# A change to a kernel

A Trainium2 kernel in Tile for eight cores. Each change is traced through the code before it is run; then its result is given, and at the end why.

## The inputs

From the reference program:

~~~python
kernel_name = 'mk_macaron_d1_jaxref_r8_a635c9'
~~~

The reference program's inputs, by name, type and shape, before any split over the cores:

~~~text
L0_attn_x: bfloat16 [4, 512, 128]
L0_attn_W_qkv: bfloat16 [128, 384]
L0_attn_b_qkv: bfloat16 [384]
L0_attn_W_proj: bfloat16 [128, 128]
L0_attn_b_proj: bfloat16 [128]
L0_ffn_Wqkv: bfloat16 [6, 128, 3072]
L0_ffn_q_scale: bfloat16 [6, 64]
L0_ffn_k_scale: bfloat16 [6, 64]
L0_ffn_Wo: bfloat16 [6, 1024, 128]
L0_ffn_ln_g: bfloat16 [6, 128]
L0_ffn_ln_b: bfloat16 [6, 128]
L0_ffn_W1: bfloat16 [6, 128, 682]
L0_ffn_b1: bfloat16 [6, 682]
L0_ffn_W2: bfloat16 [6, 341, 128]
L0_ffn_b2: bfloat16 [6, 128]
~~~

## The kernel

This version passes the check below. Parts that the changes do not touch are left out, as marked.

~~~python
import math
from contextlib import ExitStack
import ml_dtypes
import numpy as np
import concourse.bass as bass
from concourse import mybir
from concourse.libnrt import PhysicalAddress
from concourse.kernels.custom_comms.subchip_allgather import plan
F32 = mybir.dt.float32
BF16 = mybir.dt.bfloat16
ACT = mybir.ActivationFunctionType
ALU = mybir.AluOpType
DEPTH = 6
NEG = -1e30
T = 256
# ... lines 16 to 18 left out
VP, FP, TP = "o", "o", "o"
# ... lines 20 to 22 left out
def _bf(a):
    return np.ascontiguousarray(a).astype(ml_dtypes.bfloat16)
def _consts():
    p = np.arange(128)
    c = {}
    c["ident"] = np.eye(128)
    c["cmat"] = np.eye(128) - 1.0 / 128
    c["jmat"] = np.full((128, 128), 1.0 / 128)
    c["jblk"] = (p[:, None] // 32 == p[None, :] // 32).astype(float)
    slopes = np.array([2.0 ** (-0.5 * (h + 1)) for h in range(16)]) * math.sqrt(8.0)
    d0 = np.minimum(p[:, None] - p[None, :], 0)
    c["dtab"] = (slopes[None, :, None] * d0[:, None, :]).reshape(128, 16 * 128)
    kaug = np.zeros((128, 4, 256))
    qaug = np.zeros((128, 256))
    j = np.arange(256)
    tl, isb = j % 128, (j >= 128).astype(float)
    for r in range(4):
        for row, sel in ((8, isb), (10, isb), (12, 1 - isb), (14, isb)):
            qaug[32 * r + row] = -tl * sel
            qaug[32 * r + row + 1] = sel
# ... lines 43 to 48 stand in the diff
    q1 = np.arange(128)[None, :]
    qh = np.arange(32)[None, :]
    diag = np.where((pp <= q1) & (q1 <= pp + 32), 0.0, NEG)
    prev = np.where((pp < 32) & (qh <= pp), 0.0, NEG)
    c["mask"] = np.concatenate([diag, prev], axis=1)
    par = []
    for odd in range(2):
        m = np.concatenate([diag, prev if odd else np.full((128, 32), NEG)], axis=1)
# ... lines 57 to 67 left out
        par.append(np.concatenate([m, ko.reshape(128, 1024)], axis=1))
    return c, np.concatenate(par, axis=0)
def _rot():
    half = np.arange(0, 64, 2, dtype=np.float32)
    inv_freq = (1.0 / 10000.0 ** (half / 64)).astype(np.float32)
    t = np.arange(512, dtype=np.float32)
    fr = (t[:, None] * inv_freq[None, :]).astype(np.float32)
    bs = (half + 0.4 * 64) / (1.4 * 64)
    sc = bs[None, :].astype(np.float64) ** ((t - 256) / 16)[:, None]
# ... lines 77 to 79 left out
    return np.ascontiguousarray(tabs.reshape(256, 4 * T)).astype(np.float32)
class Sched:
# ... lines 82 to 84 left out
    def boost(self, eng, nm):
        b = self.SENDB if eng == "PL" and nm[0] == "h" else 0.0
        if nm[0] == "n":
            return 1000.0
        if nm[0] in "af" and nm[1].isdigit():
# ... lines 90 to 99 left out
    def op(self, eng, dur, fn, reads=(), writes=(), alloc=(), tab=None, mode="f", after=(), low=0.0, at=0.0):
        k = len(self.ops)
        deps = {}
        for nm in reads:
            d = self.last[nm]
            for q in d:
                deps[q] = max(deps.get(q, 0.0), self.lat(self.ops[q]["eng"], eng))
        for nm, lat in after:
            for q in self.last.get(nm, ()):
                deps[q] = max(deps.get(q, 0.0), lat)
        banks = set()
        for nm in list(reads) + list(writes):
            if nm in self.refs:
                banks.add(nm)
        for nm, tag in alloc:
            self.refs[nm] = dict(tag=tag, n=0, bank=None)
            banks.add(nm)
        for nm in banks:
            self.refs[nm]["n"] += 1
        self.ops.append(dict(t=at, eng=eng, dur=dur, fn=fn, deps=deps, alloc=list(alloc), banks=banks, tab=tab, mode=mode, low=low, boost=self.boost(eng, (list(writes) + [a[0] for a in alloc] + [""])[0]), nm=(list(writes) + [a[0] for a in alloc] + [""])[0]))
        for nm in writes:
            self.last[nm] = [k]
        for nm, tag in alloc:
            if nm not in writes:
                self.last[nm] = [k]
        return k
# ... lines 126 to 131 left out
    def run(self, banks):
# ... lines 133 to 143 left out
        mode, tab = "f", "L"
# ... lines 145 to 148 left out
        order = []
        while rdy:
# ... lines 151 to 185 left out
            if o["tab"] and o["tab"] != tab:
                tab = o["tab"]
# ... lines 188 to 234 left out
def _plain_consts():
# ... lines 236 to 238 left out
    mask = np.stack([np.where(kk < 32, NEG, base), base, base, base], axis=1)
# ... lines 240 to 252 left out
    return _bf(np.concatenate(mats, axis=1)), np.ascontiguousarray(f32)
def _plain(tc, nc, ins, outs):
    V, A, G, PE, D = nc.vector, nc.scalar, nc.gpsimd, nc.tensor, nc.sync
    with ExitStack() as es:
        cp = es.enter_context(tc.sbuf_pool(name="pconst", bufs=1))
# ... lines 258 to 263 left out
        ident, cmat, jmat, blk = (mats[:, i, :] for i in range(4))
        mask = tb[:, 0:640].rearrange("p (b k) -> p b k", b=4)
# ... lines 266 to 268 left out
        def mm(out, lhsT, rhs, start=True, stop=True):
            PE.matmul(out, lhsT, rhs, start=start, stop=stop, skip_group_check=True)
# ... lines 271 to 280 left out
        xb, sq, lv, rs, xn = sb("pxb", [128, 512], BF16), sb("psq", [128, 512], BF16), sb("plv", [128, 512]), sb("prs", [128, 512]), sb("pxn", [128, 512])
# ... lines 282 to 293 left out
        gl, u = sb("pgl", [128, 512], BF16), sb("pu", [128, 512], BF16)
        wag, wpj = sb("pwag", [128, 384], BF16), sb("pwpj", [128, 128], BF16)
        bq, bqf, bp, bpf = sb("pbq", [8, 48], BF16), sb("pbqf", [8, 48]), sb("pbp", [128, 1], BF16), sb("pbpf", [128, 1])
        bv, onerow = sb("pbv", [1, 128], BF16), sb("ponerow", [1, 128], BF16)
        V.memset(onerow[:], 1.0)
        bb, gs, ge, gp = sb("pbb", [128, 512]), sb("pgs", [128, 512]), sb("pge", [128, 512]), sb("pgp", [128, 512], BF16)
        gm = sb("pgm", [128, 2])
        qg, kg, vg = sb("pqg", [8, 512], BF16), sb("pkg", [8, 512], BF16), sb("pvg", [128, 4, 128], BF16)
# ... lines 302 to 316 left out
        def heads(l, hp):
# ... lines 318 to 341 left out
            for h in range(2):
                pr = slice(64 * h, 64 * h + 64)
# ... lines 344 to 371 left out
        def layer(l):
# ... lines 373 to 380 left out
            for i in range(6):
                n = (128, 128, 85)[i % 3]
                off = 341 * (i // 3) + 128 * (i % 3)
# ... lines 384 to 398 left out
            for i in range(3):
                n, off = (128, 128, 85)[i], 128 * i
# ... lines 401 to 444 left out
        D.dma_start(out=bq[:], in_=ins["L0_attn_b_qkv"][:].rearrange("(h d) -> d h", d=8))
        D.dma_start(out=bv[:], in_=ins["L0_attn_b_qkv"][256:384].rearrange("(o n) -> o n", o=1))
        D.dma_start(out=bp[:], in_=ins["L0_attn_b_proj"][:].rearrange("(n o) -> n o", o=1))
        V.tensor_copy(bqf[:], bq[:])
        V.tensor_copy(bpf[:], bp[:])
        with tc.For_i(0, 4, 1) as b:
            D.dma_start(out=xt[:], in_=ins["L0_attn_x"][bass.ds(b, 1)].rearrange("o (k p) c -> p (o k) c", p=128))
# ... lines 452 to 457 left out
            D.dma_start(out=outs[0][bass.ds(b, 1)].rearrange("o (k p) c -> p (o k) c", p=128), in_=osb[:])
def kernel(tc, ins, outs):
    nc = tc.nc
    with ExitStack() as es:
        cp = es.enter_context(tc.sbuf_pool(name="const", bufs=1))
        wk = es.enter_context(tc.sbuf_pool(name="work", bufs=2))
        ps = es.enter_context(tc.psum_pool(name="psum", bufs=1))
        unsafe = _build(tc, nc, ins, outs, cp, wk, ps)
    with tc.If(unsafe > 0):
        _plain(tc, nc, ins, outs)
def _build(tc, nc, ins, outs, cp, wk, ps):
    V, A, G, PE = nc.vector, nc.scalar, nc.gpsimd, nc.tensor
    POOL = mybir.EngineType.Pool
    B = 128
    banks = {t: [ps.tile([128, 512], F32, name=f"{t}{i}")[:] for i in range(c)] for t, c in CAP}
    bufs = dict(sq=4, lns=3, rn=4, xh=4, aa=3, bb=3, pt=4, om=4)
    for nm, c in bufs.items():
        banks["b." + nm] = [None] * c
    S = Sched()
    S.load = lambda tab: A.preload_act_table_set(LNEXP if tab == "L" else GELU)
    def mm(out, lhsT, rhs, start=True, stop=True):
        PE.matmul(out, lhsT, rhs, start=start, stop=stop, skip_group_check=True)
    def pe(cols):
        return cols * 0.00051 + 0.003
    def act(cols, psum=True, bias=False):
        return (cols + (61 if psum else 112) + 112 * bias) / 1200.0
    def stt(cols):
        return dve(cols) + 0.06
# ... lines 486 to 492 stand in the diff
        o += cst[k].shape[1]
    early, late = offs["kaug"][0], offs["dtab"][0]
    call = np.concatenate([cst[k] for k in order], axis=1)
    cdram = nc.inline_tensor(_bf(call), name="consts")
    rdram = nc.inline_tensor(_rot(), name="rot")
    pdram = nc.inline_tensor(_bf(par), name="par")
    csb = cp.tile([128, early], BF16, name="csb")
    csb2 = cp.tile([128, late - early], BF16, name="csb2")
    psb = cp.tile([128, 160], BF16, name="psb")
    rot = cp.tile([128, 4, T], F32, name="rot")
    pid = nc.sync.partition_id()
    x_in = ins["L0_attn_x"].rearrange("b (s q p) c -> b s q p c", s=2, q=2)
    xtm = cp.tile([128, 2, 128], BF16, name="xtm")
    for st in range(2):
        nc.sync.dma_start(out=xtm[:, st, :], in_=x_in[bass.ds(nc.s_assert_within(pid >> 1, 0, 3, skip_runtime_bounds_check_because="pid is below 8"), 1), st, bass.ds(pid & 1, 1)].rearrange("b q p c -> (b q p) c"))
    nc.scalar.dma_start(out=csb[:], in_=cdram[:, 0:early])
    xno = cp.tile([128, T], BF16, name="xno")
# ... lines 510 to 512 left out
    def C(k):
        off, n = offs[k]
        return csb[:, off:off + n] if off < early else csb2[:, off - early:off - early + n]
    ident, cmat, jmat, jblk = C("ident"), C("cmat"), C("jmat"), C("jblk")
    kaug = C("kaug").rearrange("p (g c) -> p g c", g=4)
    qaug = C("qaug")
    msk = [psb[:].rearrange("p (o c) -> p o c", o=1).to_broadcast([128, 2, 160]), C("mask").rearrange("p (o c) -> p o c", o=1).to_broadcast([128, 2, 160])]
# ... lines 520 to 528 left out
    for b in range(2):
        v = cp.tile([128, 16, 65], BF16, name=f"v{b}")
        G.memset(v[:, :, 64:65], 1.0)
        vt.append(v)
    wraw, wv, wo, w2, w1r = [], [], [], [], []
    def load(l):
        t = wk.tile([128, 2048], BF16, name="wraw", tag="wraw", bufs=2)
        nc.sync.dma_start(out=t[:], in_=ins["L0_ffn_Wqkv"][l][:, 0:2048])
        wraw.append(t)
        if l == 0:
            nc.sync.dma_start(out=rot[:], in_=rdram[bass.ds((pid & 1) * 128, 128), :].rearrange("p (a t) -> p a t", a=4))
        t = cp.tile([128, 1024], BF16, name=f"wv{l}")
        nc.sync.dma_start(out=t[:], in_=ins["L0_ffn_Wqkv"][l][:, 2048:3072])
        wv.append(t)
        if l == 0:
            nc.sync.dma_start(out=psb[:], in_=pdram[bass.ds((pid & 1) * 128, 128), 0:160])
# ... lines 545 to 552 stand in the diff
        nc.sync.dma_start(out=t[0:85, 2, :], in_=ins["L0_ffn_W2"][l][256:341, :])
        w2.append(t)
    rows = cp.tile([6, 3, 128], BF16, name="rows")
    for i, k in enumerate(["L0_ffn_ln_g", "L0_ffn_ln_b", "L0_ffn_b2"]):
        nc.scalar.dma_start(out=rows[:, i, :], in_=ins[k][:, :])
    srow = cp.tile([6, 2, 64], BF16, name="srow")
    nc.scalar.dma_start(out=srow[:, 0, :], in_=ins["L0_ffn_q_scale"][:, :])
    nc.scalar.dma_start(out=srow[:, 1, :], in_=ins["L0_ffn_k_scale"][:, :])
    b1all = cp.tile([6, 682], BF16, name="b1all")
    nc.scalar.dma_start(out=b1all[:], in_=ins["L0_ffn_b1"][:, :])
# ... lines 563 to 567 left out
    tabs, b1t, w1g, wqk = {}, {}, {}, {}
    MC = [(0, 128), (128, 128), (256, 85)]
    A.preload_act_table_set(LNEXP)
    t0 = banks["o"][0]
    vps = t0[:, 0:18].rearrange("p (a l) -> p a l", a=3)
    for i in range(3):
        mm(vps[:, i, :], rows[0:6, i, :], ident[0:6, 0:6])
    vec = cp.tile([128, 3, 6], F32, name="vec")
    V.tensor_copy(vec[:], vps)
    lnb = cp.tile([128, 6], BF16, name="lnb")
    V.tensor_copy(lnb[:], vps[:, 1, :])
# ... lines 579 to 582 left out
    for i in range(4):
        mm(sps[:, i, :], srep[0:6, i].rearrange("l r f -> l (r f)"), ident[0:6, 0:6])
    svec = cp.tile([128, 4, 6], F32, name="svec")
    V.tensor_scalar(svec[:], sps, 4096.0, None, ALU.mult)
    snv = cp.tile([128, 4, 6], F32, name="snv")
    V.tensor_scalar(snv[:], sps, -4096.0, None, ALU.mult)
    S.warm = lambda bank, n: mm(bank[:, 0:n], ident, csb[:, 0:n])
    rk, rv, rx, rm = {}, {}, {}, {}
    z0, zs = [], []
    for st in range(2):
        for i in range(DEPTH):
            rx[i, st] = cp.tile([128, 1], F32, name=f"rx{i}_{st}")
            rm[i, st] = cp.tile([128, 1], F32, name=f"rm{i}_{st}")
            rv[i, st] = cp.tile([32, 16 * 65], BF16, name=f"rv{i}_{st}")
            zero = [] if st else [rx[i, st], rm[i, st], rv[i, st]]
            for g in range(4):
                rk[i, st, g] = cp.tile([128, 64 + 96], BF16, name=f"rk{i}_{st}_{g}")
                zero.append(rk[i, st, g])
# ... lines 601 to 606 stand in the diff
        for s in range(2):
            def f(s=s):
                src = wraw[l][:].rearrange("k (m r s f) -> k m r s f", r=4, s=2, f=32)
                dst = wp_[:].rearrange("k z g s r f -> k (z g) s r f")
# ... lines 611 to 633 stand in the diff
        first = (call, l) == (0, 0)
        names = []
        for z in range(2):
            for kind in range(2):
                for s in range(2):
                    def f(z=z, kind=kind, s=s):
                        src = rot[:, 2 * z + kind, :].rearrange("p (a t) -> p a t", a=2)
                        sc = (svec if kind == 0 or s == 0 else snv)[:, 2 * z + s, l:l + 1]
                        (V if first else G).tensor_scalar(tb[:, kind, :, s, z, :], src, sc, None, ALU.mult)
                    nm = f"tab{call}.{l}.{z}{kind}{s}"
                    names.append(nm)
                    S.op("DVE" if first else "PL", 0.263 if first else 0.9, f, at=4.0 if first else 0.0, writes=[nm], after=[(a, 0.1) for a in after], low=40 * (l > 0 or call > 0))
        S.join(f"tab{call}.{l}", names)
    def neighbours(me, st):
        return (st == 0 or me.rank == 0), (st == 1 or me.rank == 1)
    def send_next(cc, sem, st, dsts, src):
        for arm in tc.SwitchCoreId([POOL], n=128):
            me = plan(2, 0)[arm.pa.phys]
            if neighbours(me, st)[0]:
                w = me.writes[1 - me.rank]
                pa = PhysicalAddress.from_phys(w.dst)
                dst = dsts[st if me.rank == 0 else 1]
                cc.remote_dma(dst, src, remote_sem=cc.sems[sem + (0 if me.rank == 0 and st == 0 else 1)], pid=pa.pnc, routing_id=pa.rid, dma_engine_mask=w.engines)
# ... lines 657 to 663 left out
    def swap_pair(cc, sem, dst, src):
        for arm in tc.SwitchCoreId([POOL], n=128):
            me = plan(2, 0)[arm.pa.phys]
            w = me.writes[1 - me.rank]
            pa = PhysicalAddress.from_phys(w.dst)
            cc.remote_dma(dst, src, remote_sem=cc.sems[sem], pid=pa.pnc, routing_id=pa.rid, dma_engine_mask=w.engines)
            cc.wait_inc(cc.sems[sem], 8, acquire=[dst])
# ... lines 671 to 675 left out
    def msg(cc, call, l, i, st, dsts, src, reads, key):
        S.op("PL", 0.35, lambda: send_next(cc, semof(call, l, i), st, dsts, src()), reads=reads, writes=[f"{key}.{st}"])
# ... lines 678 to 680 left out
    def newx():
        return wk.tile([128, B], F32, name="x", tag="x", bufs=8)
# ... lines 683 to 689 left out
        S.op("DVE", 0.069, lambda: V.tensor_copy(box["xs"][64:128, 0:1], h[64:128, :]), reads=[k + "xs0"], writes=[k + "xs2"], after=halo(hkey, st))
        S.join(k + "xs", [k + "xs0", k + "xs1", k + "xs2"])
        return box
    def ln(k, rd, get, n=B):
        box = {}
        S.op("PE", pe(n), lambda: mm(S(k + "y")[:, 0:n], cmat, get()), reads=rd, writes=[k + "y"], alloc=[(k + "y", TP)])
        def f1():
# ... lines 697 to 700 left out
        def f2():
# ... lines 702 to 709 left out
    def attn_layer(cc, call, l, st, xin):
# ... lines 711 to 713 left out
        W = {}
# ... lines 715 to 717 left out
            def f():
                d, sr = vt[st][:, 8 * hf:8 * hf + 8, 0:64], S(k + f"V{hf}").rearrange("p (h d) -> p h d", h=8)
                if hf:
                    A.copy(d, sr)
                else:
                    V.tensor_copy(d, sr)
            S.op("ACT" if hf else "DVE", act(512) if hf else dve(512), f, reads=[k + f"V{hf}"], writes=[k + f"v{hf}"])
        def scores(gp, h):
            ks = k + f"{gp}{h}."
            def f():
                t = [S(ks + f"S{i}")[:, 0:320].rearrange("p (g c) -> p g c", g=2) for i in range(2)]
                for i in range(2):
                    mm(t[i], ident, msk[st], True, False)
                for a in range(2):
                    g, qk = gp + a, W[gp + a, "qk"]
                    for s in range(2):
                        for hb in range(2):
                            for i in range(2):
                                pr = slice(32 * (2 * h + i), 32 * (2 * h + i) + 32)
                                if hb == 0:
                                    mm(t[i][:, a, 0:128], qk[pr, s, 1, :], qk[pr, s, 0, :], False, s == 1)
                                else:
                                    mm(t[i][:, a, 128:160], rk[l, st, g][pr, 32 * s:32 * s + 128], qk[pr, s, 0, 0:32], False, s == 1)
            S.op("PE", 2 * pe(320) + 4 * pe(160) + 0.11, f, reads=[k + f"{gp}.qk", k + f"{gp + 1}.qk"], writes=[ks + "S0", ks + "S1"],
                 alloc=[(ks + f"S{i}", "o") for i in range(2)], mode="r", after=halo(kh + f"k{gp}", st) + halo(kh + f"k{gp + 1}", st))
            for i in range(2):
                def f(i=i):
                    if i == 0:
                        W[gp, h, "pt"] = wk.tile([128, 2, 2, 160], BF16, name="pt", tag="pt", bufs=bufs["pt"])
                    A.activation(W[gp, h, "pt"][:, i].rearrange("p g c -> p (g c)"), S(ks + f"S{i}")[:, 0:320], ACT.Exp, scale=8.0)
                S.op("ACT", act(320), f, reads=[ks + f"S{i}"] + ([ks + "pt0"] if i else []), writes=[ks + f"pt{i}"], tab="L", alloc=[] if i else [(ks + "pt0", "b.pt")])
        def pvs(g):
            kg = k + f"{g}."
            gp, ga = g & 2, g & 1
            def f(g=g, kg=kg):
                ot = S(kg + "O")[:, 0:260].rearrange("p (r d) -> p r d", r=4)
                vh = rv[l, st][:].rearrange("p (h d) -> p h d", h=16)
                pt = [W[gp, r // 2, "pt"][:, r % 2, ga] for r in range(4)]
                for r in range(4):
                    mm(ot[:, r, :], pt[r][:, 0:128], vt[st][:, 4 * g + r, :], r == 0, False)
                for r in range(4):
                    mm(ot[0:32, r, :], pt[r][0:32, 128:160], vh[:, 4 * g + r, :], False, True)
            S.op("PE", 8 * pe(65) + 0.11, f, reads=[k + f"{gp}{h}.pt{i}" for h in range(2) for i in range(2)] + [k + "v"], writes=[kg + "O"], alloc=[(kg + "O", "o")], mode="c",
                 after=halo(kh + "v", st))
            def f(g=g, kg=kg):
                c0 = 16 * (12 * call + 2 * l + st) + 4 * g
                W[g, "rd"] = recips[:, c0:c0 + 4].rearrange("p (r o) -> p r o", o=1)
                V.reciprocal(W[g, "rd"], S(kg + "O")[:, 0:260].rearrange("p (r d) -> p r d", r=4)[:, :, 64:65])
            S.op("DVE", 0.09, f, reads=[kg + "O"], writes=[kg + "rd"])
            recips_of.append(kg + "rd")
            def f(g=g, kg=kg):
                ot = S(kg + "O")[:, 0:260].rearrange("p (r d) -> p r d", r=4)
                W[g, "om"] = wk.tile([128, 4, 64], BF16, name="om", tag="om", bufs=bufs["om"])
                V.tensor_tensor(W[g, "om"][:], ot[:, :, 0:64], W[g, "rd"].to_broadcast([128, 4, 64]), ALU.mult)
            S.op("DVE", dve(256), f, reads=[kg + "O", kg + "rd"], writes=[kg + "om"], alloc=[(kg + "om", "b.om")])
            def f(g=g, kg=kg):
                t = S(kg + "O")[:, 384:512].bitcast(BF16).rearrange("p (i t) -> p i t", i=2)
                for i in range(2):
                    PE.transpose(t[:, i, :], W[g, "om"][:, 2 * i:2 * i + 2, :].rearrange("p r d -> p (r d)"), ident)
            S.op("PE", 2 * pe(B), f, reads=[kg + "om", kg + "O"], writes=[kg + "T"])
            def f(g=g, kg=kg):
                W[g, "oT"] = wk.tile([128, 2, B], BF16, name="oT", tag="oT", bufs=8)
                V.tensor_copy(W[g, "oT"][:], S(kg + "O")[:, 384:512].bitcast(BF16).rearrange("p (i t) -> p i t", i=2))
            S.op("DVE", dve(256, 2), f, reads=[kg + "T", kg + "O"], writes=[kg + "oT"])
        for g in range(4):
            kg = k + f"{g}."
            def f(g=g, kg=kg):
                t = S(kg + "P").rearrange("p (s z t) -> p s z t", z=2, s=2)
                for z in range(2):
                    for s in range(2):
                        mm(t[:, s, z, :], wqk[l][:, z, g, s].rearrange("k r f -> k (r f)"), bx["xs"][:])
            S.op("PE", 4 * pe(B), f, reads=[k + "xs", f"wqk{l}"], writes=[kg + "P"], alloc=[(kg + "P", "p")])
            def f(g=g, kg=kg):
                W[g, "sq"] = wk.tile([128, 2, 2, B], BF16, name="sq", tag="sq", bufs=bufs["sq"])
                A.activation(W[g, "sq"][:].rearrange("p s z t -> p (s z t)"), S(kg + "P"), ACT.Square)
            S.op("ACT", act(512), f, reads=[kg + "P"], writes=[kg + "sq"], alloc=[(kg + "sq", "b.sq")])
            def f(g=g, kg=kg):
                for s in range(2):
                    mm(S(kg + "J")[:, 0:256], jblk, W[g, "sq"][:, s].rearrange("p z t -> p (z t)"), s == 0, s == 1)
            S.op("PE", 2 * pe(256), f, reads=[kg + "sq"], writes=[kg + "J"], alloc=[(kg + "J", "o")])
            def f(g=g, kg=kg):
                W[g, "ln"] = wk.tile([128, 256], F32, name="lns", tag="lns", bufs=bufs["lns"])
                A.activation(W[g, "ln"][:], S(kg + "J")[:, 0:256], ACT.Ln, scale=float(2.0 ** 24), bias=tinyb[:])
            S.op("ACT", act(256, True, True), f, reads=[kg + "J"], writes=[kg + "ln"], tab="L", alloc=[(kg + "ln", "b.lns")])
            def f(g=g, kg=kg):
                W[g, "rn"] = wk.tile([128, 1, 2 * B], BF16, name="rn", tag="rn", bufs=bufs["rn"])
                A.activation(W[g, "rn"][:, 0, :], W[g, "ln"][:], ACT.Exp, scale=-0.5)
            S.op("ACT", act(256, False), f, reads=[kg + "ln"], writes=[kg + "rn"], tab="L", alloc=[(kg + "rn", "b.rn")])
            def f(g=g, kg=kg):
                W[g, "xh"] = wk.tile([128, 2, 2, B], BF16, name="xh", tag="xh", bufs=bufs["xh"])
                t = S(kg + "P").rearrange("p (s c) -> p s c", s=2)
                V.scalar_tensor_tensor(W[g, "xh"][:].rearrange("p s z t -> p s (z t)"), W[g, "rn"][:].to_broadcast([128, 2, 2 * B]), 1e12 / 4096, t, ALU.min, ALU.mult)
            S.op("DVE", dve(512), f, reads=[kg + "P", kg + "rn"], writes=[kg + "xh"], alloc=[(kg + "xh", "b.xh")])
            for kind in range(2):
                def f(g=g, kind=kind):
                    W[g, kind] = wk.tile([128, 2, 2, B], BF16, name="ab"[kind] * 2, tag="ab"[kind] * 2, bufs=bufs["aa"])
                    V.tensor_tensor(W[g, kind][:], W[g, "xh"][:], tabs[call, l][:, kind, st], ALU.mult)
# ... lines 815 to 823 stand in the diff
            S.op("PL", 0.18, f, reads=[kg + "qk"], writes=[kg + "khs"])
            msg(cc, call, l, g, st, [rk[l, 0, g][:, 0:64], rk[l, 1, g][:, 0:64]], lambda g=g: W[g, "khs"][:].rearrange("p s t -> p (s t)"),
                [kg + "khs"], kh + f"k{g}")
            if g == 0:
                vproj(0)
                vproj(1)
                S.join(k + "v", [k + "v0", k + "v1"])
                msg(cc, call, l, 4, st, [rv[l, 0][0:32, :], rv[l, 1][0:32, :]], lambda: vt[st][96:128].rearrange("p h d -> p (h d)"),
# ... lines 832 to 837 left out
        def f():
            for i in range(8):
                mm(S(k + "y")[:, 0:B], wo[l][:, i, :], W[i // 2, "oT"][:, i % 2, :], i == 0, i == 7)
        S.op("PE", 8 * pe(B), f, reads=[k + f"{g}.oT" for g in range(4)], writes=[k + "y"], alloc=[(k + "y", TP)])
        xm = k + "xm"
        def f():
            xt[xm] = newx()
            V.tensor_tensor(xt[xm][:], S(k + "y")[:, 0:B], xt[xin][:], ALU.add)
        S.op("DVE", dve(B), f, reads=[k + "y", xin], writes=[xm])
        msg(cc, call, l, 5, st, [rm[l, 0][64:128, :], rm[l, 1][64:128, :]], lambda: xt[xm][64:128, B - 1:B], [xm], kh + "m")
        return xm
    def ffn_layer(cc, call, l, st, xin):
        k = f"f{call}.{l}.{st}."
        bx = shifted(k, st, xin, rm[l, st], f"h{call}.{l}.m")
        bl = ln(k, [k + "xs"], lambda: bx["xs"][:])
        W = {}
        def f():
            W["xn"] = wk.tile([128, B], BF16, name="xn", tag="xn", bufs=3)
# ... lines 856 to 878 stand in the diff
                mm(S(k + "G")[:, 384:512], w2[l][0:n, i, :], W["u"][0:n, i, :], i == 0, i == 2)
        S.op("PE", 3 * pe(B), f, reads=[k + "u", k + "G"], writes=[k + "z"])
        xo = k + "xo"
        def f():
            xt[xo] = newx()
            V.scalar_tensor_tensor(xt[xo][:], S(k + "G")[:, 384:512], vec[:, 2, l:l + 1], xt[xin][:], ALU.add, ALU.add)
        S.op("DVE", stt(B), f, reads=[k + "z", k + "G", xin], writes=[xo])
        return xo
    X = [cp.tile([128, B], F32, name=f"X{st}") for st in range(2)]
    def macaron_ffn(cc, call, Xn):
        items = []
        for l in range(DEPTH):
            for i, bufs in [(6, rx), (4, rv), (5, rm)]:
                sl = slice(0, 32) if i == 4 else slice(64, 128)
                items.append((semof(call, l, i), [bufs[l, 0][sl, :], bufs[l, 1][sl, :]]))
            for g in range(4):
                items.append((semof(call, l, g), [rk[l, 0, g][:, 0:64], rk[l, 1, g][:, 0:64]]))
        S.op("PL", 2.0, lambda: recv_all(cc, items), reads=Xn, writes=[f"recv{call}"])
        cur = []
        for st in range(2):
            k = f"n{call}.{st}."
            box = {}
            def f(st=st, box=box):
                box["xb"] = wk.tile([128, B], BF16, name="xb", tag="xb")
                V.tensor_copy(box["xb"][:], X[st][:])
            S.op("DVE", 0.135, f, reads=[Xn[st]], writes=[k + "xb"])
            bl = ln(k, [k + "xb"], lambda box=box: box["xb"][:])
            def f(k=k, bl=bl):
                xt[k + "x"] = newx()
                V.tensor_tensor(xt[k + "x"][:], S(k + "y")[:, 0:B], bl["rs"][:], ALU.mult)
            S.op("DVE", dve(B), f, reads=[k + "y", k + "rs"], writes=[k + "x"])
            cur.append(k + "x")
        for l in range(DEPTH):
            for st in range(2):
                msg(cc, call, l, 6, st, [rx[l, 0][64:128, :], rx[l, 1][64:128, :]], lambda nm=cur[st]: xt[nm][64:128, B - 1:B], [cur[st], f"recv{call}"], f"h{call}.{l}.x")
            if call == 0:
                def f(l=l):
                    if l + 1 < DEPTH:
                        load(l + 1)
                    else:
                        nc.sync.dma_start(out=wag[:], in_=ins["L0_attn_W_qkv"][:, :])
                        nc.sync.dma_start(out=wpj[:], in_=ins["L0_attn_W_proj"][:, :])
                        nc.sync.dma_start(out=bag[:], in_=ins["L0_attn_b_qkv"][:].rearrange("(o n) -> o n", o=1))
                        nc.sync.dma_start(out=bpj[:], in_=ins["L0_attn_b_proj"][:].rearrange("(o n) -> o n", o=1))
                        nc.sync.dma_start(out=csb2[:], in_=cdram[:, early:late])
                S.op("PL", 0.0, f, reads=[cur[0]], writes=[f"load{l + 1}"])
                if l + 1 < DEPTH:
                    S.last[f"wready{l + 1}"] = S.last[f"load{l + 1}"]
            mids = [attn_layer(cc, call, l, st, cur[st]) for st in range(2)]
            if call == 0 and l + 1 < DEPTH:
                S.pending = l + 1
                prep_after(l + 1)
            if call == 0 or l + 1 < DEPTH:
                nl = (call, l + 1) if l + 1 < DEPTH else (1, 0)
                mktabs(*nl, after=[f"a{call}.{l}.0.0.m0"] + ([f"a{call}.{l - 1}.1.{g}.m{i}" for g in range(4) for i in range(2)] if l else [f"a0.{DEPTH - 1}.1.{g}.m{i}" for g in range(4) for i in range(2)] if call else []))
            cur = [ffn_layer(cc, call, l, st, mids[st]) for st in range(2)]
        out = []
        for st in range(2):
            nm = f"X{call}.{st}"
            S.op("DVE", dve(B), lambda st=st, c=cur[st]: V.scalar_tensor_tensor(X[st][:], xt[c][:], 0.5, X[st][:], ALU.mult, ALU.add), reads=[cur[st], Xn[st]], writes=[nm])
# ... lines 939 to 941 left out
        n0 = len(S.ops)
        prep(l)
        d = S.last[f"load{l}"][0]
        for q in range(n0, len(S.ops)):
            if not S.ops[q]["deps"]:
                S.ops[q]["deps"][d] = 12.0
    def global_attn(cc, Xn):
        dt_, ko_, wp_, br_, kg_, qg_ = {}, {}, {}, {}, {}, {}
# ... lines 950 to 957 stand in the diff
            br_["t"] = wk.tile([1, 2, 16, 32], BF16, name="brow", bufs=1)
# ... lines 959 to 964 stand in the diff
            for z in range(2):
                for g in range(4):
                    mm(bp[:, 4 * z + g:4 * z + g + 1], br_["t"][0:1, z, 4 * g:4 * g + 4, :].rearrange("k h d -> k (h d)"), one[0:1, :])
            mm(bp[:, 8:9], bpj[0:1, :], one[0:1, :])
        S.op("PE", 0.5, f, reads=["gset"], writes=["gbp"], alloc=[("gbp", "o")])
        S.op("DVE", 0.08, lambda: V.tensor_copy(gb[:], S("gbp")[:, 0:9]), reads=["gbp"], writes=["gb"])
        xnk = cp.tile([128, T], BF16, name="xnk")
        for st in range(2):
            k = f"g{st}."
            box = {}
            def f(st=st, box=box):
                box["xb"] = wk.tile([128, B], BF16, name="xb", tag="xb")
                V.tensor_copy(box["xb"][:], X[st][:])
            S.op("DVE", 0.135, f, reads=[Xn[st]], writes=[k + "xb"])
            bl = ln(k, [k + "xb"], lambda box=box: box["xb"][:])
            S.op("DVE", dve(B), lambda st=st, k=k, bl=bl: V.tensor_tensor(xnk[:, B * st:B * st + B], S(k + "y")[:, 0:B], bl["rs"][:], ALU.mult), reads=[k + "y", k + "rs"], writes=[k + "xn"])
        S.join("xnk", ["g0.xn", "g1.xn"])
        S.op("PL", 0.4, lambda: swap_pair(cc, nsem - 2, xno[:], xnk[:]), reads=["xnk"], writes=["xsw"])
        S.op("PL", 0.0, lambda: None, after=[("xsw", 5.0)], writes=["xno"])
        xns = [xnk, xno]
        xr = ["xnk", "xno"]
        vg = cp.tile([128, 4, 16, 9], BF16, name="vg")
# ... lines 987 to 993 stand in the diff
                 reads=[xr[w], "gset"], writes=[nm], alloc=[(nm, "p")])
# ... lines 995 to 1004 stand in the diff
                mm(S(nm)[:, 0:128], xns[kb // 2][:, 128 * (kb % 2):128 * (kb % 2) + 128], wag[:, 256:384], True, False)
                mm(S(nm)[:, 0:128], onerow[:], bag[0:1, 256:384], False, True)
            S.op("PE", 2 * pe(128), f1, reads=[xr[kb // 2], "gset"], writes=[nm], alloc=[(nm, "p")])
            S.op("DVE", dve(128), lambda: V.tensor_copy(vg[:, kb, :, 0:8], S(nm)[:, 0:128].rearrange("p (h d) -> p h d", h=16)), reads=[nm], writes=[nm + "s"])
        first = [True]
        pvn = []
        for w in range(2):
            for g in range(4):
# ... lines 1013 to 1016 left out
                    vblk(2 * w)
                    vblk(2 * w + 1)
                for rp in range(2):
                    hs = (2 * rp, 2 * rp + 1)
                    nm = f"gs{w}{g}{rp}"
                    def f1(w=w, g=g, hs=hs, nm=nm):
                        t = [S(nm + f"{r}") for r in hs]
# ... lines 1024 to 1030 stand in the diff
                                    c0 = T * kb + 128 * kb
                                    mm(t[i][:, c0:c0 + 128], ident, dt_["t"][:, 4 * g + r, :], False, True)
                    S.op("PE", 2 * pe(T) + (4 * pe(128) if w == 0 else 0) + 0.11, f1, reads=[f"gp0{g}0s", f"gp1{g}{w}s"], writes=[nm + f"{r}" for r in hs],
                         alloc=[(nm + f"{r}", "o") for r in hs], mode="r")
                    for r in hs:
                        pb = {}
                        def f1(r=r, pb=pb, nm=nm):
                            pb["t"] = wk.tile([128, 2, T], BF16, name="pg", tag="sq", bufs=bufs["sq"])
                            A.activation(pb["t"][:].rearrange("p a t -> p (a t)"), S(nm + f"{r}"), ACT.Exp, scale=1.0 / math.sqrt(8.0))
                        S.op("ACT", act(512), f1, reads=[nm + f"{r}"], writes=[nm + f"{r}p"], tab="L", alloc=[(nm + f"{r}p", "b.sq")])
                        def f2(w=w, g=g, r=r, pb=pb):
                            h = 4 * g + r
                            for kb in range(2):
                                for qb in range(2):
                                    mm(S("og")[:, 144 * qb + 9 * h:144 * qb + 9 * h + 9], pb["t"][:, kb, 128 * qb:128 * qb + 128], vg[:, 2 * w + kb, h, :], first[0], w == 1 and kb == 1)
                                    first[0] = False
                        al = [("og", "o")] if not pvn else []
                        S.op("PE", 4 * 0.06, f2, reads=[nm + f"{r}p", f"gv{2 * w}s", f"gv{2 * w + 1}s"] + ([] if al else ["og"]), writes=["og"], alloc=al)
                        pvn.append(1)
        res = []
        for st in range(2):
            k = f"go{st}"
            bx = {}
            def f1(st=st, bx=bx):
                ov = S("og")[:, 144 * st:144 * st + 144].rearrange("p (h d) -> p h d", h=16)
                bx["om"] = wk.tile([128, 128], BF16, name="ogm", tag="ogm")
                rd = recips[:, 384 + 16 * st:400 + 16 * st].rearrange("p (h o) -> p h o", o=1)
                V.reciprocal(rd, ov[:, :, 8:9])
                V.tensor_tensor(bx["om"][:].rearrange("p (h d) -> p h d", h=16), ov[:, :, 0:8], rd.to_broadcast([128, 16, 8]), ALU.mult)
            S.op("DVE", 0.55, f1, reads=["og"], writes=[k + "m"])
            recips_of.append(k + "m")
            S.op("PE", pe(128), lambda k=k, bx=bx: PE.transpose(S(k + "t")[:, 0:64].bitcast(BF16), bx["om"][:], ident), reads=[k + "m"], writes=[k + "t"], alloc=[(k + "t", "p")])
            def f1(k=k, bx=bx):
                bx["oT"] = wk.tile([128, 128], BF16, name="ogT", tag="ogT")
                V.tensor_copy(bx["oT"][:], S(k + "t")[:, 0:64].bitcast(BF16))
            S.op("DVE", 0.14, f1, reads=[k + "t"], writes=[k + "T"])
            S.op("PE", pe(128), lambda k=k, bx=bx: mm(S(k + "y")[:, 0:128], wpj[:], bx["oT"][:]), reads=[k + "T"], writes=[k + "y"], alloc=[(k + "y", "p")])
            S.op("DVE", dve(128), lambda k=k, st=st: V.scalar_tensor_tensor(X[st][:], S(k + "y")[:, 0:128], gb[:, 8:9], X[st][:], ALU.add, ALU.add), reads=[k + "y", Xn[st]], writes=[f"Xg{st}"])
# ... lines 1069 to 1071 left out
    nsem = (2 if TWO_SETS else 1) * NS * DEPTH + 2
    E = mybir.EngineType
    with tc.collective(replica_groups=[list(range(8))], shared_outs=shared, sems=nsem) as cc, \
# ... lines 1075 to 1077 left out
            def f(st=st):
                PE.transpose(S(f"xt{st}")[:, 0:64].bitcast(BF16), xtm[:, st, :], ident)
            S.op("PE", 0.1, f, writes=[f"xt{st}"], alloc=[(f"xt{st}", TP)])
            S.op("DVE", 0.2, lambda st=st: V.tensor_copy(X[st][:], S(f"xt{st}")[:, 0:64].bitcast(BF16)), reads=[f"xt{st}"], writes=[f"Xi{st}"])
# ... lines 1082 to 1088 left out
        def f():
            V.tensor_scalar(bad[:], recips[:], 1e-30, None, ALU.is_ge)
            V.scalar_tensor_tensor(bad[:], recips[:], 1e30, bad[:], ALU.is_le, ALU.mult)
        S.op("DVE", 1.1, f, reads=recips_of, writes=["bad"], low=20)
        def f():
            V.tensor_reduce(bad[:, 0:1], bad[:], mybir.AxisListType.X, ALU.min)
            V.tensor_scalar(badb[:], bad[:, 0:1], 1.0, None, ALU.is_lt)
        S.op("DVE", 0.7, f, reads=["bad"], writes=["badb"], low=20)
        S.op("PE", 0.1, lambda: mm(S("badp")[:, 0:1], jmat, badb[:]), reads=["badb"], writes=["badp"], alloc=[("badp", TP)], low=20)
        S.op("DVE", 0.08, lambda: V.tensor_copy(mine[:, 256:257], S("badp")[:, 0:1]), reads=["badp"], writes=["badm"], low=20)
# ... lines 1099 to 1101 left out
            def f(st=st, bx=bx):
                bx["xb"] = wk.tile([128, B], BF16, name="xb", tag="xb")
                V.tensor_copy(bx["xb"][:], X[st][:])
            S.op("DVE", 0.135, f, reads=[Xn[st]], writes=[f"fx{st}"])
            S.op("PE", 0.1, lambda st=st, bx=bx: PE.transpose(S(f"ft{st}")[:, 0:64].bitcast(BF16), bx["xb"][:], ident), reads=[f"fx{st}"], writes=[f"ft{st}"], alloc=[(f"ft{st}", TP)])
            S.op("DVE", 0.2, lambda st=st: V.tensor_copy(mine[:, 128 * st:128 * st + 128], S(f"ft{st}")[:, 0:64].bitcast(BF16)), reads=[f"ft{st}"], writes=[f"mine{st}"])
        S.run(banks)
        cc.remote_dma_broadcast_einops(every[:], mine[:], remote_sem=cc.sems[nsem - 1], repeat="R p f -> S p R f")
# ... lines 1110 to 1120 left out
~~~

## The check

Each version is built for the chip and then run in the instruction-level simulator with its race detector on. The run must end, and the outputs must be finite and agree with the reference within bounds. A version can fail by a data race, a semaphore race, a deadlock, NaN or inf, wrong values, a read of memory that it has not written, or a refusal by the build. The simulator fills memory that was never written with NaN and refuses most reads of bytes that still belong to an earlier tile. Tile gives a tile its slot at its first write; tiles of one tag take their slots in the order in which the code first writes them, while other ready work may be reordered; a deadlock over slots is found when the kernel is built. The race detector takes semaphore waits and drains, with what follows from them, as order. Queue order serves between TensorE's matmuls and transposes, except in the row-tile case below; on another engine it does not order a compute instruction's write after an earlier compute instruction's read, whatever the distance. It also counts as data races, when nothing orders them, two engines on one PSUM bank and 32-partition quadrant, reads included; two matmuls from different row tiles of one tiling mode into one bank and quadrant; and two Pool instructions in which different Q7 cores both read or both write the same 16 partitions, the cores being counted from each operand's start partition. A wait on an engine's compute instruction covers its earlier compute instructions. Most reads of SBUF or PSUM bytes last written under another tensor's name are refused, padding included.

## Change 1, to the kernel above

~~~diff
--- before.py
+++ after.py
@@ -43,6 +43,7 @@
         for g in range(4):
             kaug[32 * r + 8, g] = slopes[4 * g + r] * (1 - isb)
             kaug[32 * r + 9, g] = slopes[4 * g + r] * (tl - 256) * (1 - isb)
+    c["pick"] = np.concatenate([np.repeat((p == 32 * k).astype(float)[:, None], 128, axis=1) for k in range(4)], axis=1)
     c["kaug"] = kaug.reshape(128, 1024)
     c["qaug"] = qaug
     pp = p[:, None]
@@ -486,7 +487,7 @@
     def dve(cols, acc=1):
         return 0.066 + cols / 960.0 / acc
     cst, par = _consts()
-    order = ["ident", "cmat", "jmat", "jblk", "mask", "kaug", "qaug", "dtab"]
+    order = ["ident", "cmat", "jmat", "jblk", "mask", "pick", "kaug", "qaug", "dtab"]
     offs, o = {}, 0
     for k in order:
         offs[k] = (o, cst[k].shape[1])
@@ -545,8 +546,10 @@
         t = cp.tile([128, 8, 128], BF16, name=f"wo{l}")
         nc.sync.dma_start(out=t[:], in_=ins["L0_ffn_Wo"][l].rearrange("(c p) n -> p c n", p=128))
         wo.append(t)
-        t = cp.tile([128, 682], BF16, name=f"w1r{l}")
-        nc.sync.dma_start(out=t[:], in_=ins["L0_ffn_W1"][l])
+        t = cp.tile([128, 768], BF16, name=f"w1r{l}")
+        for h in range(2):
+            (V if l == 0 else G).memset(t[:, 384 * h + 341:384 * h + 384], 0.0)
+            nc.sync.dma_start(out=t[:, 384 * h:384 * h + 341], in_=ins["L0_ffn_W1"][l][:, 341 - 341 * h:682 - 341 * h])
         w1r.append(t)
         t = cp.tile([128, 3, 128], BF16, name=f"w2{l}")
         nc.sync.dma_start(out=t[:, 0:2, :], in_=ins["L0_ffn_W2"][l][0:256, :].rearrange("(c p) n -> p c n", p=128))
@@ -601,6 +604,10 @@
             (zs if st else z0).extend(zero)
     for i, t in enumerate(z0 + zs):
         (V if i % 3 else G).memset(t[:].bitcast(F32) if t.dtype == BF16 else t[:], 0.0)
+    brows = [cp.tile([128, 768], BF16, name=f"brows{i}") for i in range(2)]
+    for t in brows:
+        G.memset(t[:].bitcast(F32), 0.0)
+    pick = C("pick").rearrange("p (k t) -> p k t", k=4)
     def prep(l):
         wp_ = cp.tile([128, 2, 4, 2, 4, 32], BF16, name=f"wqk{l}")
         wqk[l] = wp_
@@ -611,23 +618,19 @@
                 (V if l == 0 else G).tensor_copy(dst[:, :, s], src[:, :, :, s, :])
             S.op("PL" if l else "DVE", 1.1 if l else dve(1024, 2), f, at=0.0 if l else 1.0, writes=[f"wqk{l}.{s}"], low=40 * (l > 0))
         S.join(f"wqk{l}", [f"wqk{l}.0", f"wqk{l}.1"])
-        bt = cp.tile([128, 6], F32, name=f"b1t{l}")
-        b1t[l] = bt
         nm = f"b1p{l}"
+        p0 = 32 * (l % 4)
         def f1():
-            bp = S(nm)
-            for i in range(6):
-                off, n = MC[i % 3]
-                off += 341 * (i // 3)
-                mm(bp[0:n, i:i + 1], w1r[l][:, off:off + n], lnb[:, l:l + 1], True, False)
-                mm(bp[0:n, i:i + 1], b1all[0:6, off:off + n], ident[0:6, l:l + 1], False, True)
+            for h in range(2):
+                bp = S(nm + "gh"[h])[p0:p0 + 1, 0:341]
+                off = 341 - 341 * h
+                mm(bp, lnb[:, l:l + 1], w1r[l][:, 384 * h:384 * h + 341], True, False)
+                mm(bp, ident[0:6, l:l + 1], b1all[0:6, off:off + 341], False, True)
         def f2():
-            bp = S(nm)
-            for i in (0, 3):
-                V.tensor_copy(bt[:, i:i + 2], bp[:, i:i + 2])
-                V.tensor_copy(bt[0:85, i + 2:i + 3], bp[0:85, i + 2:i + 3])
-        S.op("PE", 0.9, f1, at=0.0 if l else 8.0, writes=[nm], alloc=[(nm, "o")], low=40 * (l > 0))
-        S.op("DVE", 0.28, f2, reads=[nm], writes=[f"b1t{l}"], low=40 * (l > 0))
+            for h in range(2):
+                V.tensor_copy(brows[l // 4][p0:p0 + 1, 384 * h:384 * h + 341], S(nm + "gh"[h])[p0:p0 + 1, 0:341])
+        S.op("PE", 0.9, f1, at=0.0 if l else 8.0, writes=[nm + "g", nm + "h"], alloc=[(nm + "g", "o"), (nm + "h", "o")], low=40 * (l > 0))
+        S.op("DVE", 0.85, f2, reads=[nm + "g", nm + "h"], writes=[f"b1t{l}"], low=40 * (l > 0))
     def mktabs(call, l, after):
         tb = wk.tile([128, 2, 2, 2, 2, B], BF16, name="tab")
         tabs[call, l] = tb
@@ -815,9 +818,8 @@
                 S.op("DVE", dve(512, 2), f, reads=[kg + "xh", f"tab{call}.{l}"], writes=[kg + f"m{kind}"], alloc=[(kg + f"m{kind}", "b." + "ab"[kind] * 2)])
             def f(g=g):
                 W[g, "qk"] = wk.tile([128, 2, 2, B], BF16, name=f"qk{st}{g}", bufs=1)
-                for s in range(2):
-                    V.tensor_tensor(W[g, "qk"][:, s], W[g, 0][:, s], W[g, 1][:, 1 - s], ALU.add)
-            S.op("DVE", 2 * dve(256, 2), f, reads=[kg + "m0", kg + "m1"], writes=[kg + "qk"])
+                V.tensor_tensor(W[g, "qk"][:], W[g, 0][:], W[g, 1][:, ::-1], ALU.add)
+            S.op("DVE", dve(512, 2), f, reads=[kg + "m0", kg + "m1"], writes=[kg + "qk"])
             def f(g=g):
                 W[g, "khs"] = wk.tile([128, 2, 32], BF16, name=f"khs{g}", bufs=2)
                 G.tensor_copy(W[g, "khs"][:], W[g, "qk"][:, :, 1, B - 32:B])
@@ -856,23 +858,19 @@
             V.scalar_tensor_tensor(W["xn"][:], S(k + "y")[:, 0:B], vec[:, 0, l:l + 1], bl["rs"][:], ALU.mult, ALU.mult)
         S.op("DVE", stt(B), f, reads=[k + "y", k + "rs"], writes=[k + "xn"])
         def f():
-            for nm, o0 in (("G", 341), ("A", 0)):
+            for nm, o0 in (("G", 0), ("A", 384)):
                 for i in range(3):
-                    off, n = MC[i]
-                    mm(S(k + nm)[0:n, B * i:B * i + B], w1r[l][:, o0 + off:o0 + off + n], W["xn"][:])
-        S.op("PE", 6 * pe(B), f, reads=[k + "xn"], writes=[k + "G", k + "A"], alloc=[(k + "G", FP), (k + "A", FP)])
+                    c0 = o0 + B * i
+                    mm(S(k + nm)[:, B * i:B * i + B], w1r[l][:, c0:c0 + B], W["xn"][:], True, False)
+                    mm(S(k + nm)[:, B * i:B * i + B], brows[l // 4][:, c0:c0 + B], pick[:, l % 4, :], False, True)
+        S.op("PE", 12 * pe(B), f, reads=[k + "xn", f"b1t{l}"], writes=[k + "G", k + "A"], alloc=[(k + "G", FP), (k + "A", FP)])
         def f():
             W["gl"] = wk.tile([128, 3, B], BF16, name="gl", tag="gl")
             W["u"] = wk.tile([128, 3, B], BF16, name="u", tag="u")
-            for i in range(3):
-                n = MC[i][1]
-                A.activation(W["gl"][0:n, i, :], S(k + "G")[0:n, B * i:B * i + B], ACT.Gelu, bias=b1t[l][0:n, 3 + i:4 + i])
-        S.op("ACT", 3 * act(B, True, True), f, reads=[k + "G", f"b1t{l}"], writes=[k + "gl"], tab="G")
-        def f():
-            for i in range(3):
-                n = MC[i][1]
-                V.scalar_tensor_tensor(W["u"][0:n, i, :], S(k + "A")[0:n, B * i:B * i + B], b1t[l][0:n, i:i + 1], W["gl"][0:n, i, :], ALU.add, ALU.mult)
-        S.op("DVE", 3 * stt(B), f, reads=[k + "A", k + "gl"], writes=[k + "u"])
+            A.activation(W["gl"][:].rearrange("p i t -> p (i t)"), S(k + "G")[:, 0:384], ACT.Gelu)
+        S.op("ACT", act(384), f, reads=[k + "G"], writes=[k + "gl"], tab="G")
+        S.op("DVE", dve(384), lambda: V.tensor_tensor(W["u"][:].rearrange("p i t -> p (i t)"), S(k + "A")[:, 0:384], W["gl"][:].rearrange("p i t -> p (i t)"), ALU.mult),
+             reads=[k + "A", k + "gl"], writes=[k + "u"])
         def f():
             for i in range(3):
                 n = MC[i][1]
@@ -950,8 +948,6 @@
         def f():
             dt_["t"] = wk.tile([128, 16, 128], BF16, name="dtab", tag="wraw")
             nc.sync.dma_start(out=dt_["t"][:], in_=cdram[:, late:o].rearrange("p (h c) -> p h c", h=16))
-            ko_["t"] = wk.tile([128, 4, 256], BF16, name="kaugo", bufs=1)
-            nc.sync.dma_start(out=ko_["t"][:], in_=pdram[bass.ds((pid & 1) * 128, 128), 160:1184].rearrange("p (g c) -> p g c", g=4))
             wp_["t"] = wk.tile([128, 2, 16, 32], BF16, name="wpad", bufs=1)
             G.memset(wp_["t"][:], 0.0)
             G.tensor_copy(wp_["t"][:, :, :, 0:8], wag[:, 0:256].rearrange("k (z h d) -> k z h d", z=2, h=16))
@@ -959,6 +955,11 @@
             G.memset(br_["t"][:], 0.0)
             G.tensor_copy(br_["t"][:, :, :, 0:8], bag[:, 0:256].rearrange("k (z h d) -> k z h d", z=2, h=16))
         S.op("PL", 4.0, f, reads=[f"a0.{DEPTH - 1}.0.1.khs", f"load{DEPTH}"], writes=["gset"])
+        def f():
+            for g in range(4):
+                ko_[g] = wk.tile([128, 256], BF16, name="kaugo", tag=f"qk1{g}", bufs=1)
+                nc.sync.dma_start(out=ko_[g][:], in_=pdram[bass.ds((pid & 1) * 128, 128), 160 + 256 * g:416 + 256 * g])
+        S.op("PL", 0.3, f, reads=[f"a0.{DEPTH - 1}.1.{gp}{h}.pt1" for gp in (0, 2) for h in range(2)], writes=["gko"])
         gb = cp.tile([128, 9], F32, name="gb")
         def f():
             bp = S("gbp")
@@ -987,7 +988,8 @@
         G.memset(vg[:, :, :, 8:9], 1.0)
         def f():
             kg_["t"] = wk.tile([128, 4, 2, T], BF16, name="kg", tag="wraw")
-            qg_["t"] = wk.tile([128, 4, T], BF16, name="qg", bufs=1)
+            for g in range(4):
+                qg_[g] = wk.tile([128, T], BF16, name="qg", tag=f"qk0{g}", bufs=1)
         def proj(z, g, w):
             nm = f"gp{z}{g}{w}"
             S.op("PE", pe(T), lambda: mm(S(nm)[:, 0:T], wp_["t"][:, z, 4 * g:4 * g + 4, :].rearrange("k h d -> k (h d)"), xns[w][:]),
@@ -995,10 +997,10 @@
             def f1():
                 if not kg_:
                     f()
-                dst = qg_["t"][:, g, :] if z == 0 else kg_["t"][:, g, w, :]
-                aug = qaug if z == 0 else (kaug[:, g, :] if w == 0 else ko_["t"][:, g, :])
+                dst = qg_[g][:] if z == 0 else kg_["t"][:, g, w, :]
+                aug = qaug if z == 0 else (kaug[:, g, :] if w == 0 else ko_[g][:])
                 V.scalar_tensor_tensor(dst, S(nm)[:, 0:T], gb[:, 4 * z + g:4 * z + g + 1], aug, ALU.add, ALU.add)
-            S.op("DVE", dve(T), f1, reads=[nm, "gb"], writes=[nm + "s"])
+            S.op("DVE", dve(T), f1, reads=[nm, "gb"] + (["gko"] if w else []), writes=[nm + "s"])
         def vblk(kb):
             nm = f"gv{kb}"
             def f1():
@@ -1024,7 +1026,7 @@
                         for kb in range(2):
                             for i, r in enumerate(hs):
                                 pr = slice(32 * r, 32 * r + 32)
-                                mm(t[i][:, T * kb:T * kb + T], kg_["t"][pr, g, w, 128 * kb:128 * kb + 128], qg_["t"][pr, g, :], kb == 0, w == 1)
+                                mm(t[i][:, T * kb:T * kb + T], kg_["t"][pr, g, w, 128 * kb:128 * kb + 128], qg_[g][pr, :], kb == 0, w == 1)
                         if w == 0:
                             for i, r in enumerate(hs):
                                 for kb in range(2):
~~~

### Trace

1. The hunks, in order.
- `_consts`: new `pick`, [128, 512]. It joins `order` before `kaug`, so it sits in `csb`.
- `load`: `w1r` becomes [128, 768], with two memsets of 43 columns and two DMAs.
- Two `brows` tiles [128, 768], zeroed on Pool.
- `prep`: the bias is now a row at partition `32 * (l % 4)`, from two "o" banks; `b1t` goes.
- `attn_layer`: one add with `W[g, 1][:, ::-1]` replaces two.
- `ffn_layer`: bias through a second matmul; one Gelu and one product over 384 columns.
- `global_attn`: `kaugo` and `qg` become four tiles each, on tags `qk1{g}` and `qk0{g}`.

2. `pick`. Block k holds `(p == 32 * k)` repeated 128 times, so four blocks give 512 columns. `early = offs["kaug"][0]` now lies 512 columns later, and `csb` is sized and loaded by `early`. `C("pick")` has off < early, so it reads `csb`. `late - early` still equals kaug plus qaug, so `csb2` and its DMA `cdram[:, early:late]` are unchanged. This closes.

3. `w1r`. For h=0 the source is W1 columns 341:682 into 0:341; for h=1 it is 0:341 into 384:725. The memsets fill 341:384 and 725:768. All 768 columns are written, by disjoint writers, under one tile. The gate half is now first. `_build` calls V for l=0 and G otherwise; both may write bf16 in SBUF at a 2-byte start (offset 682 bytes). FFN reads "G" at 0 and "A" at 384, formerly 341 and 0: the same halves.

4. Bias row, first trip l=0: `p0 = 0`, bank g takes `off = 341`, bank h takes `off = 0`. `mm(bp, lnb[:, l:l+1], w1r...)` has K=128, M=1, N=341, at most 512 columns. The second has K=6, `ident[0:6, l:l+1]` picking row l of `b1all`. Middle, l=3: `p0 = 96`. Last, l=5: `p0 = 32`, in `brows[1]`. Is a one-row output at partition 96 legal? The Trainium skill's TensorE page states that the column tile follows the output's start partition, at 0/32/64/96, so it is.

5. Accumulation there: the start matmul clears its bank and quadrant and sets 341 columns; the next adds over the same columns. Each half has its own bank. Are they different row tiles? K=128 spans all rows and K=6 lies in the first strip, so they are of different modes and both start at row 0. That does not meet the check's rule. Between these two matmuls, no second row tile writes the bank.

6. `f2` copies partition p0 of PSUM to partition p0 of `brows`, fp32 to bf16, on DVE: legal, and only written bytes are read. The rest of `brows` was zeroed by `t[:].bitcast(F32)`, 384 words over 768 columns. The Pool memset precedes the DVE write in code, and Tile records that pair.

7. FFN bias matmul: out[m, t] = sum over p of `brows[p, c0+m] * pick[p, l%4, t]` = `brows[32*(l%4), c0+m]`. Rows of other layers are finite, zero or a bias, and meet zero. For l=4 and 5 `brows[1]` is used with k=0 and 1, matching p0 = 0 and 32. Could prep(l+1) write its row while layer l reads all 128 partitions? Where both accesses are to one tile, Tile orders them, and either value is multiplied by zero; at l=3 they are to two tiles, `brows[1]` and `brows[0]`.

8. Is the bias there before the read? The PE op now reads `f"b1t{l}"`. `prep_after(l + 1)` runs before the next layer's `ffn_layer`, and call 1 reuses rows that no one rewrites. In layer 0 the name must come from a `prep(0)` call in lines left out; the former Gelu op needed the same name.

9. Does a `start=True` for i=1 damage i=0? Order per bank: i=0 start, i=0 add, i=1 start, i=1 add, i=2 likewise. Clearing affects bits, not data, and each group is complete before the next start. Could the second matmul, waiting for `brows`, be overtaken by i=1's start? Same-bank TensorE pairs keep queue order under Tile, and matmuls start and complete in program order, so no.

10. Wide Gelu and product. Third block: columns 256:384 of the gate are written on all 128 partitions, since M is now 128. Padding columns 341:384 of weight and bias are zero, so PSUM holds 0 and gelu is 0. ACT reads 384 columns of G; DVE reads one PSUM input (A) and one SBUF input (`gl`). `u` is then read `[0:n]`, as before. Matmul z writes 384:512 of G after `u`, which follows the Gelu. The wider reads close on the padding memsets.

11. Precision: the bias was fp32 and is now bf16, a relative error near 2^-9 on a term beside bf16 products accumulated in fp32. That is no larger than the rounding of `xn` and the weights, so wrong values are unlikely.

12. The add: out[:, s] = W0[:, s] + W1[:, 1-s], and `[:, ::-1]` on a dim of size 2 gives 1-s. The outermost free step of `W[g, 1]` is negative, the innermost +1 on every operand. The three free dims 2, 2, 128 match those of `V.tensor_tensor(W[g, kind][:], W[g, "xh"][:], ...)`. Steps of -1 are named by the VectorE page for the innermost dim; for an outer dim the Trainium skill does not say. Whether the builder's slicing takes a negative step is not shown: a residual risk of refusal, not a finding. Both inputs are full-partition, so start quadrants agree.

13. `kaugo` on `qk1{g}`, one slot, 512 bytes in a slot of 1024. The op waits in the schedule for `a0.5.1.{gp}{h}.pt1`, which follow the scores reading both qk of each pair; the names match `ks + "pt1"` with ks = `a0.5.1.00.` and so on. One other reader is `khs`, a Pool copy. Could it be emitted after the DMA? Its message may gate the halo, in lines left out. If it came later, the DMA on the sync queue would only wait for the release, and `khs` needs nothing from that DMA. No cycle follows.

14. Slices `160 + 256 * g:416 + 256 * g` cover 160:1184 with g=3 ending at 1184, as before. Readers are the `z=1, w=1` projections, which gain `"gko"`.

15. `qg_` on `qk0{g}`: created at the first `proj`, first written at z=0. `proj` needs `xnk`, which needs X of both streams, after all layer-5 scores. Next tenant: call 1's qk, which depends on X after `go`, after every `gs` matmul reading `qg_[g][pr, :]`. Likewise for `kaugo`. The circle in step 13 does not arise here either. Both tags keep `bufs=1`.

16. Space: +1024 for `pick`, +1032 for six `w1r`, +3072 for `brows`, -4096 for `kaugo` and `qg`, -144 for `b1t`: about +0.9 KiB. The total cannot be formed; growth is small.

17. "o" banks: `b1p` now takes two at once, as every scores op does, so the capacity is at least two. The DVE copy frees both.

18. Weighing: no fault is certain. The riskiest new access is the full-width read of `w1r` and `brows` padding, closed by `memset(t[:, 384 * h + 341:384 * h + 384], 0.0)` and the `brows` memset. Slot reuse on `qk0`/`qk1` closes on the `gko` reads and on `xnk`. The remaining doubts are the negative step and tight space. The forecast is a pass.

Verdict before the run: it passes the check (chance of passing: 75 in 100).

### Result

The version passed the check.

## Why change 1 passed

A near version deadlocked:

~~~text
concourse.bass_interp.DeadlockException: Deadlock detected!
Tile qk10_19887 (needed by I-19888, InstTensorTensor from kernel.py::821) is waiting for a slot of tag 'qk10' (without tag= or offset=, a tile's tag is its name) of pool 'work' (bufs=1); all of that tag's slots are held by kaugo_19101.
If the tiles on a line above must be live at the same time, raise bufs= for their tag or give some of them another tag.
Core 0, ins I-19892, InstTensorTensor from kernel.py::821 deadlocked waiting for instruction I-19888, InstTensorTensor from kernel.py::821 to start in instruction I-19892
[cut]
~~~

From that version to this one:

~~~diff
--- before.py
+++ after.py
@@ -949,7 +949,4 @@
             dt_["t"] = wk.tile([128, 16, 128], BF16, name="dtab", tag="wraw")
             nc.sync.dma_start(out=dt_["t"][:], in_=cdram[:, late:o].rearrange("p (h c) -> p h c", h=16))
-            for g in range(4):
-                ko_[g] = wk.tile([128, 256], BF16, name="kaugo", tag=f"qk1{g}", bufs=1)
-                nc.sync.dma_start(out=ko_[g][:], in_=pdram[bass.ds((pid & 1) * 128, 128), 160 + 256 * g:416 + 256 * g])
             wp_["t"] = wk.tile([128, 2, 16, 32], BF16, name="wpad", bufs=1)
             G.memset(wp_["t"][:], 0.0)
@@ -959,4 +956,9 @@
             G.tensor_copy(br_["t"][:, :, :, 0:8], bag[:, 0:256].rearrange("k (z h d) -> k z h d", z=2, h=16))
         S.op("PL", 4.0, f, reads=[f"a0.{DEPTH - 1}.0.1.khs", f"load{DEPTH}"], writes=["gset"])
+        def f():
+            for g in range(4):
+                ko_[g] = wk.tile([128, 256], BF16, name="kaugo", tag=f"qk1{g}", bufs=1)
+                nc.sync.dma_start(out=ko_[g][:], in_=pdram[bass.ds((pid & 1) * 128, 128), 160 + 256 * g:416 + 256 * g])
+        S.op("PL", 0.3, f, reads=[f"a0.{DEPTH - 1}.1.{gp}{h}.pt1" for gp in (0, 2) for h in range(2)], writes=["gko"])
         gb = cp.tile([128, 9], F32, name="gb")
         def f():
@@ -999,5 +1001,5 @@
                 aug = qaug if z == 0 else (kaug[:, g, :] if w == 0 else ko_[g][:])
                 V.scalar_tensor_tensor(dst, S(nm)[:, 0:T], gb[:, 4 * z + g:4 * z + g + 1], aug, ALU.add, ALU.add)
-            S.op("DVE", dve(T), f1, reads=[nm, "gb"], writes=[nm + "s"])
+            S.op("DVE", dve(T), f1, reads=[nm, "gb"] + (["gko"] if w else []), writes=[nm + "s"])
         def vblk(kb):
             nm = f"gv{kb}"
~~~

The weakest place is the reuse of the one-slot tags `qk1{g}` by `kaugo`. Tile gives the slot at the first write, in code order per tag, and here code order is the order in which `S.run` emits the ops.

In the near version `kaugo` was allocated in the op that writes `gset`. That op reads only `khs` of stream 0, layer `DEPTH - 1`, and the load, so nothing in its reads held it behind stream 1's qk of that layer. The message shows the result: `kaugo_19101` holds `qk10`, and `qk10_19887`, first written by an InstTensorTensor, waits. The w = 1 projections read `kaugo`, and they need `xno`, which follows the swap of `xnk`, then both X. Stream 1's X needs that very qk. The circle is read from the code; the message names holder and waiter.

The separate op now reads `a0.{DEPTH - 1}.1.{gp}{h}.pt1` for all four pairs. Each follows scores that read `{gp}.qk` and `{gp + 1}.qk`, so all four qk tiles are written before `kaugo` takes their tags. The DMA then waits only for their readers. `(["gko"] if w else [])` keeps the DVE add of each w = 1 projection, the reader of `kaugo`, behind the new op.

`qg` on `qk0{g}` is safe because it is written only after a projection that reads `xnk`.

The trace in hindsight. The forecast was right. Step 13 decided it: the `pt1` names put every layer-5 qk of stream 1 before `kaugo`. It also tested the late `khs` reader; it did not spell out the opposite order, `kaugo` first, which is what the near version's message shows, though step 15 traces the X dependence. One remark in step 12 is false: the Trainium skill does speak of a backward step in a dim other than the innermost, since its SBUF page lists VectorE reads with a later dim stepping one row backwards as measured on trn2. The forecast does not turn on it. The result settles the doubt of step 12 about `[:, ::-1]` being accepted by the builder, and those of steps 11 and 16 about bf16 bias precision and space, for the simulator. Step 8 rested on a `prep(0)` call, and step 17 on the number of "o" banks, both in left-out lines; step 17 argued the number from the scores op.

To carry over. When a tile is moved onto another tile's one-slot tag, check that the op allocating it is scheduled behind the first write of every earlier tenant, above all where the new tile's readers depend on that tenant's result.
